# A change to a kernel

A Trainium2 kernel in raw Bass. Each change is traced through the code before it is run; then its result is given, and at the end why.

## The inputs

The reference program's inputs, by name, type and shape:

~~~text
x: float32 [50000, 128]
src: int32 [12500]
dst: int32 [12500]
edge_attr_64: float32 [12500, 64]
edge_type_3: int32 [12500]
edge_type_8: int32 [12500]
edge_weight: float32 [12500]
node_type_3: int32 [50000]
L0_gnn_Wq: float32 [128, 128]
L0_gnn_Wk: float32 [128, 128]
L0_gnn_Wv: float32 [128, 128]
L0_gnn_We: float32 [64, 128]
L0_gnn_gate: float32 [4]
L0_gnn_bias: float32 [128]
L1_gnn_W1: float32 [256, 256]
L1_gnn_b1: float32 [256]
L1_gnn_W2: float32 [256, 128]
L1_gnn_b2: float32 [128]
L2_gnn_weight: float32 [8, 128, 128]
L3_gnn_W_e: float32 [3, 128, 128]
L3_gnn_b_e: float32 [3, 128]
L3_gnn_W_n: float32 [3, 128, 512]
L3_gnn_b_n: float32 [3, 128]
~~~

## The kernel

This version passes the check below. Parts that the changes do not touch are left out, as marked.

~~~python
import itertools
from contextlib import ExitStack
import concourse.bass as bass
from concourse import mybir
F32 = mybir.dt.float32
BF16 = mybir.dt.bfloat16
I32 = mybir.dt.int32
ALU = mybir.AluOpType
ACT = mybir.ActivationFunctionType
AX_X = mybir.AxisListType.X
D = 128
R = 125
T = 4
C = R * T
EPS = 1e-5
TINY = 1e-16
BIG = 1e30
SKIP = 1 << 20
# ... lines 19 to 24 stand in the diff
    def __init__(self, eng, sem):
        self.eng, self.sem, self.k = eng, sem, 0
    def step(self, ins):
        ins.then_inc(self.sem, 1)
        self.k += 1
        self.eng.wait_ge(self.sem, self.k)
def gnn_kernel(nc, x, src, dst, srcP, dstP, eattrT, etype3, etype8, eweight, ntype3, ntypeP, Wq, Wk, Wv, We, gate,
               bias0, W1T, b1, W2, b2, Wr, WeT, beT, WnT, bn, ident_d, out):
    N, E = x.shape[0], src.shape[0]
    NC, EC = N // C, E // C
# ... lines 35 to 38 left out
    NT = WeT.shape[1]
# ... lines 40 to 50 left out
    slot_d = nc.dram_tensor("slot_d", [N, 1], I32).ap()
    ctx = ExitStack()
    with ctx:
        def sb(name, shape, dt=F32):
            return ctx.enter_context(nc.sbuf_tensor(name, shape, dt))
        def sem(name):
            return ctx.enter_context(nc.semaphore(name))
        def two(make, name, *a):
            return [make(f"{name}{i}", *a) for i in range(2)]
# ... lines 60 to 80 left out
        src_all, dst_all, nxt_all, last_all = (sb(n, [R, EC, T], I32) for n in ("src_all", "dst_all", "nxt_all", "last_all"))
# ... lines 82 to 87 left out
        fill = sb("fill", [R, N // R], I32)
        eid = sb("eid", [R, EC, T], I32)
        slot_all, ntd_all = sb("slot_all", [R, EC, T], I32), sb("ntd_all", [R, EC, T], I32)
# ... lines 91 to 98 stand in the diff
        G = 8
        bst = two(sb, "bst", [R, G * T, 6])
        msum, mdif, ve, seed, rst, nmr, tmp = (two(sb, n, [R, G * T]) for n in
                                                   ("msum", "mdif", "ve", "seed", "rst", "nmr", "tmp"))
        xs, xd = [sb(f"xs{i}", [R, T, D]) for i in range(3)], two(sb, "xd", [R, T, D])
        st, dt = sb("st", [D, R, T]), sb("dt", [D, R, T])
        stf, dtf = (a[:, :, :].rearrange("d p j -> d (p j)") for a in (st, dt))
        ea = two(sb, "ea", [ED + 1, C])
        same = two(sb, "same", [D, C])
        aux = two(sb, "aux", [D, C])
        rel = two(sb, "rel", [D, C], I32)
        off = two(sb, "off", [1, NT, C], BF16)
# ... lines 111 to 121 left out
        po = ctx.enter_context(nc.psum_tensor("po", [D, T * 512], F32))
        pa, pb, pc = (ctx.enter_context(nc.psum_tensor(n, [D, 512], F32)) for n in ("pa", "pb", "pc"))
        bank = [pt, None, None, None, None, pa, pb, pc]
        s_w, s_idx, s_slotrow, s_prep, s_scr, s_pe0, s_bp, s_const = map(
            sem, ("s_w", "s_idx", "s_slotrow", "s_prep", "s_scr", "s_pe0", "s_bp", "s_const"))
        s_fill, s_rdeg, s_rd, s_hs, s_last, s_turned, s_carry, s_before = map(
            sem, ("s_fill", "s_rdeg", "s_rd", "s_hs", "s_last", "s_turned", "s_carry", "s_before"))
        s_xin, s_res = two(sem, "s_xin"), two(sem, "s_res")
        s_read = sem("s_read")
        s_y0, s_ln, s_x1, s_x3, s_out = map(sem, ("s_y0", "s_ln", "s_x1", "s_x3", "s_out"))
        s_tx, s_xt, s_z, s_tr, s_rt = map(sem, ("s_tx", "s_xt", "s_z", "s_tr", "s_rt"))
        s_var, s_seed, s_logs = map(sem, ("s_var", "s_seed", "s_logs"))
# ... lines 134 to 150 stand in the diff
        @block.sync
        def _(sp):
            pm = lambda a: a.rearrange("(p t) -> p t", t=PM)
            sp.wait_ge(s_const, 1)
            sp.dma_start(src_all[:, :, :], srcP).then_inc(s_idx, 16)
# ... lines 156 to 171 left out
            def load_dense(d):
                sp.wait_ge(s_y0, at(d - 1))
                sp.dma_start(flat(xin[d % 2]), x_c[d]).then_inc(s_xin[d % 2], 16)
            def store_dense(d):
                sp.wait_ge(s_out, d + 1)
                sp.dma_start(out_c[d], flat(res[d % 2])).then_inc(s_res[d % 2], 16)
# ... lines 178 to 188 left out
            sp.dma_start(slot_d.rearrange("(p t) o -> p (t o)", p=R), fill[:, :]).then_inc(s_slotrow, 16)
# ... lines 190 to 192 left out
            def features0(c):
                b, q = c % 2, ph[0]
                sp.wait_ge(q["pA"], at(c - 1))
                sp.wait_ge(q["vE"], at(c - 1))
                sp.dma_start(ea[b][0:ED, :], eattrT[:, cols(c)]).then_inc(q["aux"][b], 16)
                sp.dma_start(ea[b][ED:ED + 1, :], eweight[0:1, cols(c)]).then_inc(q["aux"][b], 16)
                sp.dma_start(aux[b][:, :], to_all(start_d, c)).then_inc(q["aux"][b], 16)
            def store_sources0(c):
                b, q = c % 2, ph[0]
                sp.wait_ge(q["nS"], c + 1)
                sp.dma_start(rows(s_rows[0])[c], flat(so[b])).then_inc(q["stS"][b], 16)
            def store_targets0(c):
                b, q = c % 2, ph[0]
                sp.wait_ge(q["nD"], c + 1)
                sp.dma_start(rows(d_rows[0])[c], flat(do[b])).then_inc(q["stD"][b], 16)
            features0(0)
# ... lines 209 to 215 stand in the diff
                    sp.wait_ge(s_rd, 1)
                    sp.dma_start(row(rdeg_d), rdeg_p[:, :]).then_inc(s_rdeg, 16)
                if c >= 1:
                    store_sources0(c - 1)
                if c >= 2:
                    store_targets0(c - 2)
# ... lines 222 to 232 stand in the diff
                    if p < 2:
                        sp.wait_ge(ph[p]["stS"][b], (1 + p) * 16 * n)
                    sp.wait_ge(ph[p]["stD"][b], 16 * n)
            def rows1(c):
                b, q = c % 2, ph[1]
                sp.wait_ge(q["g"][b], (c // 2) * (16 * T))
                if c >= 3:
                    sp.wait_ge(s_ln, chain_of(block_of(1, c - 3)) + 1)
                sp.dma_start(flat(xs[c % 3]), rows(s_rows[0])[c]).then_inc(q["ld"][b], 16)
            def targets1(c):
                b, q = c % 2, ph[1]
                if c >= 2:
                    sp.wait_ge(s_ln, chain_of(block_of(1, c - 2)) + 1)
                sp.dma_start(flat(xd[b]), rows(d_rows[0])[c]).then_inc(q["aux"][b], 16)
                sp.dma_start(same[b][:, :], to_all(same_d, c)).then_inc(q["aux"][b], 16)
                sp.dma_start(aux[b][:, :], to_all(rdeg_d, c)).then_inc(q["aux"][b], 16)
            def store1(c):
                b, q = c % 2, ph[1]
                sp.wait_ge(q["nS"], c + 1)
                sp.dma_start(rows(s_rows[1])[c], flat(so[b])).then_inc(q["stS"][b], 16)
                sp.dma_start(rows(s_rows[2])[c], flat(so3[b])).then_inc(q["stS"][b], 16)
                sp.wait_ge(q["nD"], c + 1)
                sp.dma_start(rows(d_rows[1])[c], flat(do[b])).then_inc(q["stD"][b], 16)
            stored(0)
            sp.wait_ge(s_rdeg, 16)
            rows1(0)
            targets1(0)
# ... lines 260 to 274 stand in the diff
                sp.dma_start(flat(xs[b]), rows(s_rows[1])[c]).then_inc(q["ld"][b], 16)
            def relations2(c):
                b, q = c % 2, ph[2]
                sp.wait_ge(q["vM"], at((c - 1) * REL))
                sp.dma_start(rel[b][:, :], to_all(etype8, c)).then_inc(q["rl"][b], 16)
            def targets2(c):
                b, q = c % 2, ph[2]
                if c >= 2:
                    sp.wait_ge(s_ln, chain_of(block_of(2, c - 2)) + 1)
                sp.dma_start(flat(xd[b]), rows(d_rows[1])[c]).then_inc(q["aux"][b], 16)
                sp.dma_start(same[b][:, :], to_all(same_d, c)).then_inc(q["aux"][b], 16)
            def store2(c):
                b, q = c % 2, ph[2]
                sp.wait_ge(q["nD"], c + 1)
                sp.dma_start(rows(d_rows[2])[c], flat(do[b])).then_inc(q["stD"][b], 16)
# ... lines 290 to 292 left out
            targets2(0)
            sources2(1)
            relations2(1)
# ... lines 296 to 314 stand in the diff
                sp.wait_ge(q["tS"], at(c - 1))
                sp.wait_ge(q["pM"], at((c - 1) * NT))
                sp.dma_start(flat(xs[b]), rows(s_rows[2])[c]).then_inc(q["ld"][b], 16)
                sp.dma_start(off[b][:, :, :], off_d[:, cols(c)][None]).then_inc(q["ld"][b], 16)
            def targets3(c):
                b, q = c % 2, ph[3]
                sp.wait_ge(q["rd"], at(c - 1))
                sp.dma_start(flat(xd[b]), rows(d_rows[2])[c]).then_inc(q["aux"][b], 16)
                sp.dma_start(same[b][:, :], to_all(same_d, c)).then_inc(q["aux"][b], 16)
# ... lines 324 to 336 left out
        of_type = lambda t: slots[:, :, t, :]
        of_z = slots[:, :, NT, :]
        by_tile = lambda k: k[:, 0:C].rearrange("d (j p) -> d j p", j=T)
        bias_rows = bias_bc[:, :].unsqueeze(1).broadcast_to([R, T, D])
        @block.gpsimd
        def _(pool):
# ... lines 343 to 349 left out
            def gather(to, table, index, bound):
                return nc.gpsimd.indirect_dma_start(
                    out=to, out_offset=None, in_=table,
                    in_offset=bass.IndirectOffsetOnAxis(ap=index, axis=0),
                    bounds_check=bound, oob_is_err=False)
            def scatter(table, index, of):
# ... lines 356 to 365 stand in the diff
                gather(xd[b][:, j, :], x, dst_all[:, c, j:j + 1], N - 1).then_inc(q["g"][b], 16)
            def edge_bias(c):
                b, q = c % 2, ph[0]
                pool.wait_ge(q["g"][b], counted(c, 32 * T))
                pool.wait_ge(q["nS"], at(c - 1))
                pool.wait_ge(q["nF"], at(c - 1))
                nc.gpsimd.tensor_tensor(ysb[b][:, :, :], xs[b][:, :, :], bias_rows, ALU.add)
                nc.gpsimd.tensor_tensor(xdb[b][:, :, :], xd[b][:, :, :], bias_rows, ALU.add).then_inc(q["yb"], 1)
            def marks0(c):
                q = ph[0]
                for j in range(T):
                    scatter(slot_d, last_all[:, c, j:j + 1], eid[:, c, j:j + 1]).then_inc(q["sc"][c % 2], 16)
            pool.wait_ge(s_const, 2)
            pool.wait_ge(s_idx, 96)
# ... lines 380 to 387 stand in the diff
            pool.wait_ge(s_prep, 2)
# ... lines 389 to 433 stand in the diff
                for j in range(T):
                    gather(xs[b][:, j, :], d_rows[p - 1], slot_all[:, c, j:j + 1], E - 1).then_inc(q["g"][b], 16)
            def types2(c):
                for j in range(T):
                    gather(ntd_all[:, c, j:j + 1], ntype3, dst_all[:, c, j:j + 1], N - 1).then_inc(ph[2]["gi"][c % 2], 16)
            landed(2)
# ... lines 440 to 447 stand in the diff
            def results3(c):
                b, q = c % 2, ph[3]
                if c == 0:
                    for k in range(2):
                        pool.wait_ge(s_res[k], 16 * (NC // 2))
                pool.wait_ge(q["nD"], c + 1)
                for j in range(T):
                    scatter(out, last_all[:, c, j:j + 1], do[b][:, j, :]).then_inc(q["sc"][b], 16)
# ... lines 456 to 458 left out
            for c in range(EC):
                if there(c + 2):
# ... lines 461 to 464 left out
            for b in range(2):
                pool.wait_ge(ph[3]["sc"][b], 16 * T * ((EC + 1 - b) // 2))
        @block.vector
        def _(dve):
# ... lines 469 to 481 left out
            V.tensor_scalar(start_p[:, :], same_p[:, :], -1.0, BIG, ALU.add, ALU.mult).then_inc(s_prep, 1)
# ... lines 483 to 506 left out
            for part, p in ((bhi, 0), (bmid, 32), (blo, 64)):
                V.tensor_copy(ball[p:p + 1, :, :], part[p:p + 1, :, :])
                last = V.tensor_copy(bedge[p:p + 1, :, :], part[p:p + 1, NT:NT + 1, :].broadcast_to([1, T, D]))
            last.then_inc(s_bp, 1)
# ... lines 511 to 516 left out
            V.scalar_tensor_tensor(out=last_all[:, :, :], in0=more_all[:, :, :], scalar=float(SKIP), in1=dst_all[:, :, :],
                                   op0=ALU.mult, op1=ALU.add).then_inc(s_prep, 1)
# ... lines 519 to 524 left out
            def stats(y, s, g):
                for j in range(T):
                    last = V.bn_stats(bst[s][:, g * T + j, :], y[:, j, :])
                return last
            def variances(s, n, twice):
                g, both = slice(0, n * T), twice * T
                b_, ms, md, v, q = (a[s] for a in (bst, msum, mdif, ve, tmp))
                V.tensor_tensor(md[:, g], b_[:, g, 1], b_[:, g, 4], ALU.subtract)
                V.tensor_tensor(ms[:, g], b_[:, g, 1], b_[:, g, 4], ALU.add)
                step(V.tensor_tensor(v[:, g], b_[:, g, 2], b_[:, g, 5], ALU.add))
                step(V.scalar_tensor_tensor(out=q[:, g], in0=md[:, g], scalar=D / 4.0, in1=md[:, g], op0=ALU.mult, op1=ALU.mult))
                step(V.tensor_tensor(v[:, g], v[:, g], q[:, g], ALU.add))
                if twice:
                    last = V.tensor_scalar(v[:, 0:both], v[:, 0:both], 1.0 + EPS, D * EPS * EPS, ALU.mult, ALU.add)
                if n > twice:
                    last = V.tensor_scalar(v[:, both:n * T], v[:, both:n * T], D * EPS, None, ALU.add)
                last.then_inc(s_var, 1)
            seeds = itertools.count(1)
            def scales(s, n, done):
                g = slice(0, n * T)
                ms, v, e, r, t, m = (a[s] for a in (msum, ve, seed, rst, tmp, nmr))
                dve.wait_ge(s_seed, next(seeds))
                step(V.scalar_tensor_tensor(out=t[:, g], in0=e[:, g], scalar=-0.5 * ROOT, in1=e[:, g], op0=ALU.mult, op1=ALU.mult))
                step(V.tensor_tensor(t[:, g], t[:, g], v[:, g], ALU.mult))
                step(V.scalar_tensor_tensor(out=r[:, g], in0=t[:, g], scalar=1.5 * ROOT, in1=e[:, g], op0=ALU.add, op1=ALU.mult))
                V.scalar_tensor_tensor(out=m[:, g], in0=ms[:, g], scalar=-0.5, in1=r[:, g],
                                       op0=ALU.mult, op1=ALU.mult).then_inc(done, 1)
            def read(d):
                second, third = (0 <= d - k < NC for k in (LAG, 2 * LAG))
                m = d - 2 * LAG
# ... lines 555 to 568 stand in the diff
                last.then_inc(s_read, 1)
                dve.wait_ge(s_read, d + 1)
# ... lines 571 to 583 stand in the diff
            def scores(c):
                b, q = c % 2, ph[0]
                dve.wait_ge(q["eL"], c + 1)
                dve.wait_ge(q["aux"][b], counted(c, 48))
                V.tensor_tensor(score, score, pc[:, 0:C], ALU.max).then_inc(q["vL"], 1)
                dve.wait_ge(q["vL"], c + 1)
                step(scan(run, 0, aux[b][:, :], score, ALU.add, ALU.max))
                step(V.tensor_tensor(wb, run[:, 0, 0:C], aux[b][:, :], ALU.add))
# ... lines 592 to 599 left out
            def value_sums(c):
# ... lines 601 to 603 left out
                scan(run, 1, wb, wc, ALU.mult, ALU.add, on_from(run, 1)).then_inc(q["vA"], 1)
            def target_rows0(c, s):
                b, q = c % 2, ph[0]
                dve.wait_ge(q["pR"], c + 1)
                dve.wait_ge(q["yb"], c + 1)
                dve.wait_ge(q["nD"], c)
                dve.wait_ge(q["eN"], c + 1)
                step(V.reciprocal(den[:, :], den[:, :]))
                step(V.tensor_tensor(yd[:, :, :].rearrange("p j (h k) -> p (j h) k", h=H),
                                     pb[0:R, 0:T * D].rearrange("p (g k) -> p g k", k=HC),
                                     den[:, :].unsqueeze(2).broadcast_to([R, T * H, HC]), ALU.mult))
                V.tensor_tensor(yd[:, :, :], yd[:, :, :], xdb[b][:, :, :], ALU.add).then_inc(q["nF"], 1)
                dve.wait_ge(q["nF"], c + 1)
                return stats(yd, s, 7)
            scores(0)
            for c in range(EC):
                s = chain_of(2 * c) % 2
                q = ph[0]
                read(2 * c)
                measure(2 * c, s, (4, 0, 2))
                dve.wait_ge(q["yb"], c + 1)
                stats(ysb[c % 2], s, 6)
                if c >= 1:
                    target_rows0(c - 1, s)
                read(2 * c + 1)
                step(measure(2 * c + 1, s, (5, 1, 3)))
                variances(s, 8, 2)
                weight_sums(c)
                scales(s, 8, s_ln)
# ... lines 633 to 641 stand in the diff
                dve.wait_ge(q["aux"][b], counted(c, 48))
                dve.wait_ge(q["pR"], c)
                step(scan(run, 0, same[b][:, :], stf, ALU.mult, ALU.add, on_from(run, 0)))
                V.tensor_tensor(aggf, run[:, 0, 1:C + 1], aux[b][:, :], ALU.mult).then_inc(q["vA"], 1)
            def edge_rows1(c, s):
# ... lines 647 to 650 left out
                V.scalar_tensor_tensor(out=ys[:, :, :], in0=flat_bank(pa), scalar=0.0, in1=xs[c % 3][:, :, :],
                                       op0=ALU.max, op1=ALU.add)
                V.scalar_tensor_tensor(out=yd[:, :, :], in0=flat_bank(pb), scalar=0.0, in1=xd[b][:, :, :],
                                       op0=ALU.max, op1=ALU.add).then_inc(q["rd"], 1)
                dve.wait_ge(q["rd"], c + 1)
                stats(ys, s, 4)
                last = stats(yd, s, 5)
                step(last)
# ... lines 659 to 661 left out
            for c in range(EC):
                d = block_of(1, c)
                s = chain_of(d) % 2
                read(d)
                measure(d, s, (3, 0, 2))
                step(edge_rows1(c, s))
                variances(s, 6, 2)
# ... lines 669 to 674 stand in the diff
                dve.wait_ge(q["rl"][b], counted(c, 16))
                dve.wait_ge(q["pM"], c * REL)
# ... lines 677 to 679 left out
            def target_rows2(c, s):
# ... lines 681 to 683 left out
                step(V.tensor_tensor(yd[:, :, :], xd[b][:, :, :], flat_bank(pa), ALU.add))
                return stats(yd, s, 3)
# ... lines 686 to 688 left out
            for c in range(EC):
                b, q = c % 2, ph[2]
                d = block_of(2, c)
                s = chain_of(d) % 2
                dve.wait_ge(q["aux"][b], counted(c, 32))
                dve.wait_ge(q["pM"], (c + 1) * REL)
                dve.wait_ge(q["pR"], c)
                scan(run, 0, same[b][:, :], pb[:, 0:C], ALU.mult, ALU.add, on_from(run, 0)).then_inc(q["vA"], 1)
                if there(c + 1):
                    masks(c + 1, range(EARLY, REL))
                read(d)
                measure(d, s, (2, 0, 1))
                step(target_rows2(c, s))
                variances(s, 4, 1)
# ... lines 703 to 714 stand in the diff
                dve.wait_ge(q["aux"][b], counted(c, 32))
                dve.wait_ge(q["pR"], at(c - 1))
                for t in range(NT):
                    dve.wait_ge(q["eX"], c * NT + (t + 1))
                    scan(m, t, same[b][:, :], masked[:, t, :], ALU.mult, ALU.add,
                         before[:, t, C:C + 1]).then_inc(q["vA"], 1)
            def updated_rows(c):
                b, q = c % 2, ph[3]
                dve.wait_ge(q["pR"], c + 1)
                step(V.copy_predicated(of_type(0), bc(ntd_all[:, c, :]), of_type(1)))
                step(V.copy_predicated(of_type(0), bc(ntd2_all[:, c, :]), of_type(2)))
                dve.wait_ge(q["nD"], c)
                V.scalar_tensor_tensor(out=yd[:, :, :], in0=xd[b][:, :, :], scalar=2.0, in1=of_type(0),
                                       op0=ALU.mult, op1=ALU.add).then_inc(q["rd"], 1)
                dve.wait_ge(q["rd"], c + 1)
                step(stats(yd, b, 0))
            for b in range(2):
                dve.wait_ge(ph[2]["gi"][b], 16 * T * ((EC + 1 - b) // 2))
# ... lines 733 to 735 left out
            dve.wait_ge(s_out, NC)
# ... lines 737 to 745 left out
        def _(act):
            A = nc.scalar.activation
            seeds = itertools.count(1)
            def normalize(to, y, s, g):
                for j in range(T):
                    k = g * T + j
                    last = A(to[:, j, :], y[:, j, :], ACT.Identity, scale=rst[s][:, k:k + 1], bias=nmr[s][:, k:k + 1])
                return last
            def first_roots(s, n):
                k = next(seeds)
                act.wait_ge(s_var, k)
                A(seed[s][:, 0:n * T], ve[s][:, 0:n * T], ACT.Ln).then_inc(s_logs, 1)
                act.wait_ge(s_logs, k)
                A(seed[s][:, 0:n * T], seed[s][:, 0:n * T], ACT.Exp, scale=-0.5).then_inc(s_seed, 1)
# ... lines 760 to 773 stand in the diff
                    A(rt[:, :, :], by_tile(pt), ACT.Relu).then_inc(s_rt, 1)
# ... lines 775 to 780 stand in the diff
                act.wait_ge(q["tS"], c + 1)
                A(natural(st), by_tile(bank[k]), ACT.Copy).then_inc(q["eS"], 1)
# ... lines 783 to 785 left out
                A(natural(to), by_tile(bank[k]), func).then_inc(q["eD"], 1)
            def front0(c):
# ... lines 788 to 793 stand in the diff
            def weights0(c):
                q = ph[0]
# ... lines 796 to 804 left out
            def source_rows0(c, s):
                b, q = c % 2, ph[0]
                act.wait_ge(q["stS"][b], (c // 2) * 16)
                normalize(so[b], ysb[b], s, 6).then_inc(q["nS"], 1)
            def target_rows0(c, s):
                b, q = c % 2, ph[0]
                act.wait_ge(q["stD"][b], (c // 2) * 16)
                normalize(do[b], yd, s, 7).then_inc(q["nD"], 1)
# ... lines 813 to 823 stand in the diff
                if c < EC - 1:
                    evacuate_dense(2 * c)
                    weights0(c + 1)
                rows_of(2 * c + 1, s, (5, 1))
                source_rows0(c, s)
                if c >= 1:
                    target_rows0(c - 1, s)
                results_of(2 * c, s, 2)
                results_of(2 * c + 1, s, 3)
                if c < EC - 1:
# ... lines 834 to 842 stand in the diff
                b, q = c % 2, ph[1]
                d = block_of(1, c)
                k = chain_of(d)
                evacuate_dense(d - 2)
                if there(c + 1):
                    evacuate_sources(c + 1, 1, 7)
                    evacuate_targets(c + 1, 1, 7, dt, ACT.Copy)
                first_roots(k % 2, 6)
                act.wait_ge(s_ln, k + 1)
                rows_of(d, k % 2, (3, 0))
                act.wait_ge(q["stS"][b], (c // 2) * 32)
                normalize(so[b], ys, k % 2, 4)
                normalize(so3[b], ys, k % 2, 1).then_inc(q["nS"], 1)
# ... lines 856 to 861 stand in the diff
            for c in range(EC):
                b, q = c % 2, ph[2]
                d = block_of(2, c)
                k = chain_of(d)
                evacuate_dense(d - 2)
                if there(c + 2):
                    act.wait_ge(q["vM"], (c + 2) * REL)
                    evacuate_sources(c + 2, 2, 7)
                first_roots(k % 2, 4)
                act.wait_ge(s_ln, k + 1)
                rows_of(d, k % 2, (2, 0))
# ... lines 873 to 885 stand in the diff
                for t in range(NT):
                    act.wait_ge(q["pM"], c * NT + (t + 1))
                    act.wait_ge(q["vA"], at((c - 1) * NT + (t + 1)))
# ... lines 889 to 891 left out
            def results3(c):
                b, q = c % 2, ph[3]
                act.wait_ge(q["vN"], c + 1)
                act.wait_ge(q["sc"][b], (c // 2) * (16 * T))
                normalize(do[b], yd, b, 0).then_inc(q["nD"], 1)
# ... lines 897 to 908 left out
        def _(pe):
            mm = nc.tensor.matmul
            def turn(to, rows_):
                for j in range(T):
                    last = nc.tensor.transpose(tile_of(to, j), rows_[:, j, :], ident[0:R, 0:R])
# ... lines 914 to 919 left out
            def types(left, k, stop=True):
                for j in range(T):
                    last = mm(po[0:R, j * 512:j * 512 + NT * D], left(j), wnt[:, k, :, :].rearrange("k t d -> k (t d)"), start=False, stop=stop, skip_group_check=True)
                return last
            def product(to, left, right, stop=True):
                for j in range(T):
                    last = mm(to[0:R, j * D:(j + 1) * D], left(j), right, start=False, stop=stop and j == T - 1, skip_group_check=True)
# ... lines 927 to 931 left out
            for a in range(2):
                for k in range(2):
                    last = mm(po[:, a * D:(a + 1) * D], w1t[:, k, a * D:(a + 1) * D], w2[:, k, :], start=k == 0, stop=k == 1)
            last.then_inc(s_pe0, 1)
# ... lines 936 to 943 left out
            def dense_turns(d):
                first, second = (0 <= d - k < NC for k in (0, LAG))
                if second:
                    pe.wait_ge(s_x3, d - 2)
                    pe.wait_ge(s_xt, min(d, NC))
                    turn(pt, x3[(d - LAG) % 4]).then_inc(s_tr, 1)
                if first:
                    pe.wait_ge(s_x1, d + 1)
                    if second:
                        pe.wait_ge(s_rt, d - 2)
                    else:
                        pe.wait_ge(s_xt, d)
                    turn(pt, x1[d % 4]).then_inc(s_tx, 1)
            def dense_products(d):
                first, second = (0 <= d - k < NC for k in (0, LAG))
                if first or second:
                    pe.wait_ge(s_read, d + 3)
                    biased_slots(NT + 1)
                if second:
                    pe.wait_ge(s_rt, d - 2)
                    last = types(lambda j: rt[:, j, :], 0)
                if first:
                    pe.wait_ge(s_xt, d + 1)
                    for j in range(T):
                        last = mm(po[0:R, j * 512 + NT * D:(j + 1) * 512], xt[:, j, :], wab[:, 0, :], start=False, stop=True, skip_group_check=True)
                if first or second:
                    last.then_inc(s_z, 1)
            def front0(c):
                b, q = c % 2, ph[0]
                pe.wait_ge(q["g"][b], counted(c, 32 * T))
                pe.wait_ge(s_xt, at(2 * c - 2))
# ... lines 975 to 978 left out
                pe.wait_ge(q["aux"][b], counted(c, 48))
                pe.wait_ge(q["vL"], c)
                pe.wait_ge(q["eN"], at(c - 1))
# ... lines 982 to 990 left out
            def back0(c):
# ... lines 992 to 997 left out
                for j in range(T):
                    to = pc[0:R, C + j * H:C + (j + 1) * H] if j < T - 1 else pa[0:R, C:C + H]
                    last = mm(to, run_tile(run, 2, j), headsel[:, :], start=True, stop=True)
                last.then_inc(q["pR"], 1)
# ... lines 1002 to 1015 left out
            def turns1(c):
                b, q = c % 2, ph[1]
                pe.wait_ge(q["g"][b], counted(c, 16 * T))
                pe.wait_ge(q["aux"][b], counted(c, 48))
# ... lines 1020 to 1023 left out
            def products1(c):
                q = ph[1]
                pe.wait_ge(q["rd"], c)
                pe.wait_ge(q["eS"], c + 1)
                biased(pa)
                product(pa, lambda j: st[:, :, j], wab[:, 0, :])
# ... lines 1030 to 1035 stand in the diff
            products1(0)
            for c in range(EC):
                q = ph[1]
                pe.wait_ge(q["vA"], c + 1)
                product(pb, lambda j: agg[:, :, j], wab[:, 1, :]).then_inc(q["pR"], 1)
                d = block_of(1, c)
                dense_turns(d - 2)
                if there(c + 1):
                    turns1(c + 1)
                dense_products(d - 2)
                if there(c + 1):
                    products1(c + 1)
            def turns2(c):
                b, q = c % 2, ph[2]
                pe.wait_ge(q["g"][b], counted(c, 16 * T))
                pe.wait_ge(q["eS"], c)
                turn(pc, xs[b]).then_inc(q["tS"], 1)
            def relations2(c):
                q = ph[2]
                pe.wait_ge(q["vA"], c)
# ... lines 1056 to 1061 stand in the diff
            turns2(1)
            for c in range(EC):
                q = ph[2]
                pe.wait_ge(q["vA"], c + 1)
                pe.wait_ge(s_ln, chain_of(block_of(2, c) - 1) + 1)
                for j in range(T):
                    last = nc.tensor.transpose(pa[0:R, j * D:(j + 1) * D], run_tile(run, 0, j), ident[:, :])
                last.then_inc(q["pR"], 1)
                d = block_of(2, c)
                dense_turns(d - 2)
                if there(c + 1):
                    relations2(c + 1)
# ... lines 1074 to 1080 stand in the diff
                b, q = c % 2, ph[3]
                pe.wait_ge(q["g"][b], counted(c, 16 * T))
                pe.wait_ge(q["ld"][b], counted(c, 32))
# ... lines 1084 to 1086 left out
                for t in range(NT):
                    pe.wait_ge(q["eX"], at((c - 1) * NT + t + 1))
                    mm(bank[5 + t][:, 0:C], ones_bf[0:1, :], off[b][0:1, t, :], start=True, stop=False)
                    mm(bank[5 + t][:, 0:C], wet[:, t, :], stf, start=False, stop=True).then_inc(q["pM"], 1)
            def targets(c):
                b, q = c % 2, ph[3]
                pe.wait_ge(q["aux"][b], counted(c, 32))
                pe.wait_ge(q["eS"], c + 1)
                turn(pt, xd[b]).then_inc(q["tD"], 1)
            pe.wait_ge(s_rt, NC)
            pe.wait_ge(s_read, NC + 2 * LAG)
            messages(0)
            targets(0)
            for c in range(EC):
# ... lines 1101 to 1110 left out
                for k in range(NT):
                    pe.wait_ge(q["vA"], c * NT + (k + 1))
                    last = types(lambda j: run_tile(sums, k, j), 1 + k, stop=k == NT - 1)
                last.then_inc(q["pR"], 1)
# ... lines 1115 to 1143 left out
~~~

## The check

Each version is built for the chip and then run in the instruction-level simulator with its race detector on. The run must end, and the outputs must be finite and agree with the reference within bounds. A version can fail by a data race, a semaphore race, a deadlock, NaN or inf, wrong values, a read of memory that it has not written, or a refusal by the build. The simulator fills memory that was never written with NaN and refuses most reads of bytes that still belong to an earlier tile.

## Change 1, to the kernel above

~~~diff
--- before.py
+++ after.py
@@ -19,6 +19,7 @@
 ROOT = float(D) ** 0.5
 LAG = 3
 EARLY = 2
+GAP = 2
 def at(count):
     return max(count, 0)
 class Chain:
@@ -91,8 +92,7 @@
         xin = two(sb, "xin", [R, T, D])
         nt_all, nt2_all = sb("nt_all", [R, NC, T], I32), sb("nt2_all", [R, NC, T], I32)
         ntd2_all = sb("ntd2_all", [R, EC, T], I32)
-        y0, x1, x3 = ([sb(f"{n}_{i}", [R, T, D]) for i in range(4)] for n in ("y0", "x1", "x3"))
-        y1, sel = two(sb, "y1_", [R, T, D]), two(sb, "sel", [R, T, D])
+        y0, x1, x3, y1, sel = ([sb(f"{n}_{i}", [R, T, D]) for i in range(4)] for n in ("y0", "x1", "x3", "y1", "sel"))
         xt = sb("xt", [D, T, R])
         rt = sb("rt", [D, T, R])
         res = two(sb, "res", [R, T, D])
@@ -134,17 +134,18 @@
         s_chain = sem("s_chain")
         SINGLE = ("tS tD eS eD eL pA pB pR vA vE vL eX nS nD nF yb eN", "tS tD eS eD pR vA nS nD rd",
                   "tS eS pM pR vA vM nD", "tS tD eS eD pM pR vA eX vN nD rd")
-        PAIRS = ("aux g stS stD sc", "ld aux g gi stS stD", "ld aux rl g gi stD", "ld aux g sc")
+        PAIRS = ("aux g stS stD sc", "ld aux g stS stD", "ld aux rl g gi stD", "ld aux g sc")
         ph = [{**{k: sem(f"layer{n}_{k}") for k in SINGLE[n].split()},
                **{k: two(sem, f"layer{n}_{k}_") for k in PAIRS[n].split()}} for n in range(4)]
+        s_slot = [sem(f"layer1_slots_{i}") for i in range(4)]
         def counted(chunk, per):
             return ((chunk // 2) + 1) * per
         def there(c):
             return c < EC
         def block_of(p, c):
-            return 2 * EC + c if p == 1 else 3 * EC + c
+            return 2 * EC + GAP + c if p == 1 else 3 * EC + 2 * GAP + c
         def chain_of(d):
-            return d // 2 if d < 2 * EC else EC + 1 + (d - 2 * EC)
+            return d // 2 if d < 2 * EC else d - EC
         NLOADS = 15 + NT
         run_tile = lambda m, k, j: m[:, k, 1:C + 1].rearrange("d (p j) -> d p j", j=T)[:, :, j]
         block = ctx.enter_context(nc.Block())
@@ -209,7 +210,6 @@
             features0(1)
             for c in range(EC):
                 load_dense(2 * c + 2)
-                load_dense(2 * c + 3)
                 if there(c + 2):
                     features0(c + 2)
                 if c == 2:
@@ -222,11 +222,16 @@
                 for d in (2 * c - 8, 2 * c - 7):
                     if d >= 0:
                         store_dense(d)
+                load_dense(2 * c + 3)
             store_sources0(EC - 1)
             store_targets0(EC - 2)
             store_dense(2 * EC - 8)
             store_dense(2 * EC - 7)
+            load_dense(2 * EC + 2)
             store_targets0(EC - 1)
+            load_dense(2 * EC + 3)
+            for d in range(2 * EC, 2 * EC + GAP):
+                store_dense(d - 6)
             def stored(p):
                 for b in range(2):
                     n = (EC + 1 - b) // 2
@@ -260,15 +265,18 @@
             rows1(1)
             for c in range(EC):
                 d = block_of(1, c)
-                if there(c + 1):
-                    targets1(c + 1)
+                load_dense(d + 2)
                 if there(c + 2):
                     rows1(c + 2)
-                load_dense(d + 2)
+                if there(c + 1):
+                    targets1(c + 1)
                 if c >= 1:
                     store1(c - 1)
                     store_dense(d - 7)
             store1(EC - 1)
+            for d in range(block_of(1, EC - 1), block_of(1, EC - 1) + GAP):
+                load_dense(d + 3)
+                store_dense(d - 6)
             def sources2(c):
                 b, q = c % 2, ph[2]
                 sp.wait_ge(q["tS"], at(c - 1))
@@ -296,19 +304,19 @@
             sources2(2)
             for c in range(EC):
                 d = block_of(2, c)
-                if there(c + 1):
-                    targets2(c + 1)
                 if there(c + 3):
                     sources2(c + 3)
                 if d + 2 < NC:
                     load_dense(d + 2)
                 if there(c + 2):
                     relations2(c + 2)
+                if there(c + 1):
+                    targets2(c + 1)
                 if c >= 1:
                     store2(c - 1)
                 store_dense(d - 7)
             store2(EC - 1)
-            for d in range(NC - 7, NC):
+            for d in range(block_of(2, EC - 1) - 6, NC):
                 store_dense(d)
             def sources3(c):
                 b, q = c % 2, ph[3]
@@ -356,10 +364,6 @@
                 return nc.gpsimd.indirect_dma_start(
                     out=table, out_offset=bass.IndirectOffsetOnAxis(ap=index, axis=0),
                     in_=of, in_offset=None, bounds_check=N - 1, oob_is_err=False)
-            def add_bias(d):
-                pool.wait_ge(s_xin[d % 2], counted(d, 16))
-                pool.wait_ge(s_x1, at(d - 3))
-                nc.gpsimd.tensor_tensor(y0[d % 4][:, :, :], xin[d % 2][:, :, :], bias_rows, ALU.add).then_inc(s_y0, 1)
             def rows0(c, j):
                 b, q = c % 2, ph[0]
                 gather(xs[b][:, j, :], x, src_all[:, c, j:j + 1], N - 1).then_inc(q["g"][b], 16)
@@ -380,8 +384,6 @@
             for j in range(T):
                 rows0(0, j)
             pool.wait_ge(s_w, 16 * NLOADS)
-            add_bias(0)
-            add_bias(1)
             for j in range(T):
                 rows0(1, j)
             pool.wait_ge(s_slotrow, 16)
@@ -389,45 +391,38 @@
             for c in range(EC):
                 q = ph[0]
                 edge_bias(c)
-                add_bias(2 * c + 2)
                 if there(c + 2):
                     pool.wait_ge(q["yb"], c + 1)
                     pool.wait_ge(q["tD"], c + 1)
-                    for j in range(T // 2):
-                        rows0(c + 2, j)
-                add_bias(2 * c + 3)
-                if there(c + 2):
-                    for j in range(T // 2, T):
+                    for j in range(T):
                         rows0(c + 2, j)
                 marks0(c)
             def landed(p):
                 for b in range(2):
                     n = (EC + 1 - b) // 2
-                    if p == 1:
-                        pool.wait_ge(ph[0]["sc"][b], 16 * T * n)
                     pool.wait_ge(ph[p - 1]["stD"][b], 16 * n)
                     pool.wait_ge(ph[p - 1]["g"][b], (32 if p == 1 else 16) * T * n)
             def slots1(c):
                 for j in range(T):
-                    gather(slot_all[:, c, j:j + 1], slot_d, src_all[:, c, j:j + 1], N - 1).then_inc(ph[1]["gi"][c % 2], 16)
+                    gather(slot_all[:, c, j:j + 1], slot_d, src_all[:, c, j:j + 1], N - 1).then_inc(s_slot[c % 4], 16)
             def rows1(c):
                 b, q = c % 2, ph[1]
-                pool.wait_ge(q["gi"][b], counted(c, 16 * T))
+                pool.wait_ge(s_slot[c % 4], (c // 4 + 1) * 16 * T)
                 pool.wait_ge(q["ld"][b], counted(c, 16))
                 for j in range(T):
                     gather(xs[c % 3][:, j, :], d_rows[0], slot_all[:, c, j:j + 1], E - 1).then_inc(q["g"][b], 16)
+            for b in range(2):
+                pool.wait_ge(ph[0]["sc"][b], 16 * T * ((EC + 1 - b) // 2))
+            for c in range(4):
+                slots1(c)
             landed(1)
-            slots1(0)
             rows1(0)
-            slots1(1)
-            slots1(2)
             rows1(1)
             for c in range(EC):
-                add_bias(block_of(1, c) + 2)
                 if there(c + 2):
                     rows1(c + 2)
-                if there(c + 3):
-                    slots1(c + 3)
+                if there(c + 4):
+                    slots1(c + 4)
             def updated(p, c):
                 b, q = c % 2, ph[p]
                 pool.wait_ge(q["ld"][b], counted(c, 16 if p == 2 else 32))
@@ -440,8 +435,6 @@
             updated(2, 0)
             updated(2, 1)
             for c in range(EC):
-                if block_of(2, c) + 2 < NC:
-                    add_bias(block_of(2, c) + 2)
                 if there(c + 2):
                     updated(2, c + 2)
                 types2(c)
@@ -555,14 +548,14 @@
                 if second or third:
                     dve.wait_ge(s_z, d - 2)
                 if second:
-                    dve.wait_ge(s_x3, at(d - 4))
-                    last = V.scalar_tensor_tensor(out=y1[(d - LAG) % 2][:, :, :], in0=of_z, scalar=0.0,
+                    dve.wait_ge(s_x3, at(d - 6))
+                    last = V.scalar_tensor_tensor(out=y1[(d - LAG) % 4][:, :, :], in0=of_z, scalar=0.0,
                                                   in1=x1[(d - LAG) % 4][:, :, :], op0=ALU.max, op1=ALU.add)
                 if third:
                     step(V.copy_predicated(of_type(0), bc(nt_all[:, m, :]), of_type(1)))
                     step(V.copy_predicated(of_type(0), bc(nt2_all[:, m, :]), of_type(2)))
-                    dve.wait_ge(s_out, at(m - 1))
-                    last = V.scalar_tensor_tensor(out=sel[m % 2][:, :, :], in0=x3[m % 4][:, :, :], scalar=2.0, in1=of_type(0),
+                    dve.wait_ge(s_out, at(m - 3))
+                    last = V.scalar_tensor_tensor(out=sel[m % 4][:, :, :], in0=x3[m % 4][:, :, :], scalar=2.0, in1=of_type(0),
                                                   op0=ALU.mult, op1=ALU.add)
                 elif not second:
                     last = V.memset(before_p[0:1, 0:1], 0.0)
@@ -571,13 +564,22 @@
             def measure(d, s, groups):
                 first, second, third = groups
                 if 0 <= d < NC:
+                    dve.wait_ge(s_xin[d % 2], counted(d, 16))
+                    dve.wait_ge(s_x1, at(d - 3))
+                    V.tensor_tensor(y0[d % 4][:, :, :], xin[d % 2][:, :, :], bias_rows, ALU.add).then_inc(s_y0, 1)
                     dve.wait_ge(s_y0, d + 1)
                     last = stats(y0[d % 4], s, first)
                 if 0 <= d - LAG < NC:
-                    last = stats(y1[(d - LAG) % 2], s, second)
+                    last = stats(y1[(d - LAG) % 4], s, second)
                 if 0 <= d - 2 * LAG < NC:
-                    last = stats(sel[(d - 2 * LAG) % 2], s, third)
+                    last = stats(sel[(d - 2 * LAG) % 4], s, third)
                 return last
+            def only_dense(d):
+                s = chain_of(d) % 2
+                read(d)
+                step(measure(d, s, (2, 0, 1)))
+                variances(s, 4, 1)
+                scales(s, 4, s_ln)
             def scan(m, k, data0, data1, op0, op1, start=None):
                 return V.tensor_tensor_scan(m[:, k, 1:C + 1], data0, data1, m[:, k, 0:1] if start is None else start, op0, op1)
             on_from = lambda m, k: m[:, k, C:C + 1]
@@ -633,9 +635,15 @@
                 value_sums(c)
                 if there(c + 1):
                     scores(c + 1)
-            step(target_rows0(EC - 1, EC % 2))
-            variances(EC % 2, 8, 2)
-            scales(EC % 2, 8, s_ln)
+            for d in range(2 * EC, 2 * EC + GAP):
+                s = chain_of(d) % 2
+                read(d)
+                last = measure(d, s, (4, 0, 2))
+                if d == 2 * EC:
+                    last = target_rows0(EC - 1, s)
+                step(last)
+                variances(s, 8, 2)
+                scales(s, 8, s_ln)
             def source_sums1(c):
                 b, q = c % 2, ph[1]
                 dve.wait_ge(q["eS"], c + 1)
@@ -669,6 +677,8 @@
                 if there(c + 1):
                     source_sums1(c + 1)
                 scales(s, 6, s_ln)
+            for d in range(block_of(1, EC), block_of(1, EC) + GAP):
+                only_dense(d)
             def masks(c, relations):
                 b, q = c % 2, ph[2]
                 dve.wait_ge(q["eS"], c + 1)
@@ -703,12 +713,8 @@
                 if there(c + 2):
                     masks(c + 2, range(EARLY))
                 scales(s, 4, s_ln)
-            for d in range(NC, NC + 2 * LAG):
-                s = chain_of(d) % 2
-                read(d)
-                step(measure(d, s, (2, 0, 1)))
-                variances(s, 4, 1)
-                scales(s, 4, s_ln)
+            for d in range(block_of(2, EC), NC + 2 * LAG):
+                only_dense(d)
             def message_sums(c):
                 b, q = c % 2, ph[3]
                 m, before = (run, run2) if b == 0 else (run2, run)
@@ -760,14 +766,14 @@
             def rows_of(d, s, groups):
                 first, second = groups
                 if 0 <= d - LAG < NC:
-                    normalize(x3[(d - LAG) % 4], y1[(d - LAG) % 2], s, second).then_inc(s_x3, 1)
+                    normalize(x3[(d - LAG) % 4], y1[(d - LAG) % 4], s, second).then_inc(s_x3, 1)
                 if 0 <= d < NC:
                     normalize(x1[d % 4], y0[d % 4], s, first).then_inc(s_x1, 1)
             def results_of(d, s, third):
                 m = d - 2 * LAG
                 if 0 <= m < NC:
                     act.wait_ge(s_res[m % 2], (m // 2) * 16)
-                    normalize(res[m % 2], sel[m % 2], s, third).then_inc(s_out, 1)
+                    normalize(res[m % 2], sel[m % 4], s, third).then_inc(s_out, 1)
             def evacuate_dense(d):
                 if 0 <= d - LAG < NC:
                     act.wait_ge(s_tr, d - 2)
@@ -775,6 +781,13 @@
                 if 0 <= d < NC:
                     act.wait_ge(s_tx, d + 1)
                     A(xt[:, :, :], by_tile(pt), ACT.Copy).then_inc(s_xt, 1)
+            def only_dense(d):
+                k = chain_of(d)
+                evacuate_dense(d - 2)
+                first_roots(k % 2, 4)
+                act.wait_ge(s_ln, k + 1)
+                rows_of(d, k % 2, (2, 0))
+                results_of(d, k % 2, 1)
             natural = lambda a: a[:, :, :].rearrange("d p j -> d j p")
             def evacuate_sources(c, p, k):
                 q = ph[p]
@@ -788,6 +801,8 @@
                 q = ph[0]
                 evacuate_sources(c, 0, 0)
                 evacuate_targets(c, 0, 0, dt, ACT.Copy)
+            def slopes0(c):
+                q = ph[0]
                 act.wait_ge(q["pA"], c + 1)
                 act.wait_ge(q["vE"], c)
                 A(score, pc[:, 0:C], ACT.Copy, scale=0.2).then_inc(q["eL"], 1)
@@ -813,11 +828,14 @@
             nc.scalar.preload_act_table_set("natural_log_exp_and_others")
             act.wait_ge(s_w, 16 * NLOADS)
             front0(0)
+            slopes0(0)
             weights0(0)
             front0(1)
             for c in range(EC):
                 s = chain_of(2 * c) % 2
                 first_roots(s, 8)
+                if there(c + 1):
+                    slopes0(c + 1)
                 act.wait_ge(s_ln, c + 1)
                 rows_of(2 * c, s, (4, 0))
                 sums0(c)
@@ -834,9 +852,15 @@
                     evacuate_dense(2 * c + 1)
                 if there(c + 2):
                     front0(c + 2)
-            first_roots(EC % 2, 8)
-            act.wait_ge(s_ln, EC + 1)
-            target_rows0(EC - 1, EC % 2)
+            for d in range(2 * EC, 2 * EC + GAP):
+                k = chain_of(d)
+                evacuate_dense(d - 2)
+                first_roots(k % 2, 8)
+                act.wait_ge(s_ln, k + 1)
+                if d == 2 * EC:
+                    target_rows0(EC - 1, k % 2)
+                rows_of(d, k % 2, (4, 0))
+                results_of(d, k % 2, 2)
             evacuate_sources(0, 1, 7)
             evacuate_targets(0, 1, 7, dt, ACT.Copy)
             for c in range(EC):
@@ -856,6 +880,8 @@
                 act.wait_ge(q["stD"][b], (c // 2) * 16)
                 normalize(do[b], yd, k % 2, 5).then_inc(q["nD"], 1)
                 results_of(d, k % 2, 2)
+            for d in range(block_of(1, EC), block_of(1, EC) + GAP):
+                only_dense(d)
             evacuate_sources(0, 2, 7)
             act.wait_ge(ph[2]["vM"], REL)
             evacuate_sources(1, 2, 7)
@@ -873,13 +899,8 @@
                 act.wait_ge(q["stD"][b], (c // 2) * 16)
                 normalize(do[b], yd, k % 2, 3).then_inc(q["nD"], 1)
                 results_of(d, k % 2, 1)
-            for d in range(NC, NC + 2 * LAG):
-                k = chain_of(d)
-                evacuate_dense(d - 2)
-                first_roots(k % 2, 4)
-                act.wait_ge(s_ln, k + 1)
-                rows_of(d, k % 2, (2, 0))
-                results_of(d, k % 2, 1)
+            for d in range(block_of(2, EC), NC + 2 * LAG):
+                only_dense(d)
             def messages3(c):
                 q = ph[3]
                 evacuate_sources(c, 3, 0)
@@ -1030,6 +1051,9 @@
                 pe.wait_ge(q["eD"], c + 1)
                 biased(pb)
                 product(pb, lambda j: dt[:, :, j], wab[:, 0, :], stop=False)
+            for d in range(2 * EC, 2 * EC + GAP):
+                dense_turns(d - 2)
+                dense_products(d - 2)
             pe.wait_ge(ph[0]["eN"], EC)
             pe.wait_ge(ph[0]["nF"], EC)
             turns1(0)
@@ -1056,6 +1080,9 @@
                 for r in range(REL):
                     pe.wait_ge(q["vM"], c * REL + (r + 1))
                     mm(pb[:, 0:C], wr[:, r, :], masked[:, r, :], start=r == 0, stop=r == REL - 1).then_inc(q["pM"], 1)
+            for d in range(block_of(1, EC), block_of(1, EC) + GAP):
+                dense_turns(d - 2)
+                dense_products(d - 2)
             pe.wait_ge(ph[1]["rd"], EC)
             turns2(0)
             relations2(0)
@@ -1074,7 +1101,7 @@
                 if there(c + 2):
                     turns2(c + 2)
                 dense_products(d - 2)
-            for d in range(NC, NC + 2 * LAG):
+            for d in range(block_of(2, EC), NC + 2 * LAG):
                 dense_turns(d - 2)
                 dense_products(d - 2)
             def messages(c):
~~~

### Trace

1. Diff in order.
- `GAP = 2`.
- `y1`, `sel` go from two to four tiles.
- `ph[1]["gi"]` is replaced by `s_slot[0..3]`.
- `block_of` and `chain_of` are shifted.
- SP: second `load_dense` moved to the loop end, gap loads and stores added, layer 1 and 2 orders permuted.
- Pool: `add_bias` removed, slot gathers moved before `landed(1)`.
- DVE: `read` waits relaxed, `y0` written in `measure`, `only_dense` and gap loops added.
- ACT: `slopes0` split out and moved, gap loops added.
- PE: gap loops of `dense_turns` / `dense_products`.

2. Numbering. The old tail began at NC right after block 4·EC-1, so NC = 4·EC. DVE `read` now covers 0..2EC-1, gap 2EC and 2EC+1, layer 1 2EC+2..3EC+1, gap 3EC+2 and 3EC+3, layer 2 3EC+4..NC+3, tail NC+4 and NC+5. That is NC+6 reads, equal to `pe.wait_ge(s_read, NC + 2 * LAG)`. Chains: 0..EC-1, then `d - EC` gives EC at 2EC, EC+1, EC+2 and so on, one `scales` each, so every `s_ln >= k + 1` has exactly its producer.

3. PE and ACT dense numbering. PE uses `d - 2`: gap 2EC-2 and 2EC-1, layer 1 2EC..3EC-1, gap 3EC and 3EC+1, layer 2 3EC+2..NC+1, tail NC+2 and an empty NC+3. `s_z` reaches NC+3, and read(NC+5) asks for NC+3. ACT evacuations: the `c < EC - 1` branch ends at 2EC-3, and the gap continues at 2EC-2. No block is skipped or repeated.

4. Loads. Phase 0 ends with 2EC (start of the last trip) and 2EC+1 (its end), then 2EC+2 and 2EC+3. Layer 1 loads 2EC+4..3EC+3, its gap `d + 3` = 3EC+4 and 3EC+5, layer 2 from 3EC+6 up to NC-1. Each waits `s_y0 >= d-1`, so block d-2 has left `xin[d % 2]`, and `s_xin` has one load in flight per parity.

5. Stores. The phase 0 loop ends at 2EC-9, then 2EC-8, 2EC-7, gap 2EC-6, 2EC-5. Layer 1 (c ≥ 1) stores 2EC-4..3EC-6, gap 3EC-5, 3EC-4, layer 2 3EC-3..NC-4, and the final range starts at NC+3-6 = NC-3. Complete.

6. Can SP and DVE lock in phase 0? DVE trip c needs load(2c+1), the last item of SP trip c-1, which waits `s_y0 >= 2c`, given by `measure(2c-1)`. Among the items before it are `features0(c+1)` (`pA >= c`, `vE >= c`), `nS >= c-1`, `nD >= c-2` and stores 2c-10, 2c-9; these name chunk c-1 or older. ACT `results_of` of trip c-1 already gives `s_out` for block 2c-7. No cycle in the printed lines.

7. Phase 0 tail. load(2EC+2) needs `measure(2EC)`, whose load precedes it. `store_targets0(EC-1)` needs `nD = EC`, which ACT gives at gap d = 2EC after `s_ln >= EC+1`; DVE reaches that chain without load(2EC+2). `results_of(2EC)` needs `res` of block 2EC-8, stored before load(2EC+2). Closed.

8. Layer 1 order. DVE `source_sums1(c+1)` needs `targets1(c+1)`, now behind load(d+2), which waits `measure(d)`, earlier in that DVE trip, and behind `rows1(c+2)`, which waits the gather of chunk c and `s_ln` of chunk c-1. Both are already on their way. In layer 2, DVE trip c begins by waiting for `targets2(c)`, at SP trip c-1 behind load of d_{c-1}+2, `tS >= c+1` and `vM >= c*REL`. PE issued `turns2(c)` at its trip c-2, and masks of chunk c-1 finish in DVE trip c-2. For c = 1, `vM >= 0` or the prelude's masks suffice. Closed.

9. Gap 1. Load 3EC+4 waits `measure(3EC+2)`, load 3EC+5 waits `measure(3EC+3)`; their inputs were loaded in the last two layer 1 trips. `results_of(3EC+3)` writes block 3EC-3 and needs store 3EC-5, behind load 3EC+4 only. PE `dense_products(3EC+1)` needs `s_read >= 3EC+4`, the second gap read. PE then meets layer 2's `s_ln >= chain_of(3EC+3)+1`, which DVE and ACT can finish from work already issued.

10. Four-deep tiles. `y1[(d-3)%4]` last held block d-7; its reader increments `s_x3` to d-6, exactly the wait. `sel[m%4]` last held m-4; `s_out >= m-3` matches. Did the stricter old wait also guard the read of `x3[m%4]`? `s_z >= d-2` means products(d-3), after PE waited `s_x3 >= d-5` for block d-6 = m. Guarded. All four users, including `results_of`, index modulo 4.

11. `y0` on DVE. It waits `s_xin`, and `s_x1 >= d-3` frees the slot of block d-4. The write is followed by `dve.wait_ge(s_y0, d + 1)`, so `bn_stats` is not a bare same-engine read after write. The Trainium skill says the DRAIN does not make that safe; the semaphore does. Both inputs and the output are fp32 SBUF from partition 0. Is `bias_bc` ready for DVE? `scores(0)` waits `eL >= 1`, which ACT gives after `act.wait_ge(s_w, 16 * NLOADS)`. Ordered even if the unseen DVE preamble has no such wait.

12. `slopes0`. ACT order stays weights0(c), slopes0(c+1), weights0(c+1). Formerly slopes of c+1 blocked ACT before `rows_of(2c)`, and still does, so `pA` for c+1 cannot newly sit behind `s_x1 >= 2c+1`. It gained only `first_roots`, whose `s_var` precedes `scores(c+1)` on DVE. Question: can PE `back0(c)` write `pc[0:R, C+...]` while ACT now reads `pc[:, 0:C]` later? The old order put that ACT read before `s_seed`, hence before `value_sums(c)`; this edge is gone. DVE itself reads `pc` in `scores(c+1)` after `value_sums(c)`, so the passing kernel needs an edge from `vL` to those matmuls, and `vL` follows `eL`, covering ACT as well. The waits at lines 992-997 are left out, so this remains the least certain place.

13. Statistics slots. The phase 0 gap uses groups (4,0,2) and 7 with n = 8; ACT uses (4,0), 2 and 7. Groups 5, 6 and, at 2EC+1, 7 hold older finite numbers that nothing normalizes. `only_dense` uses (2,0,1) on both engines, with `twice` = 1 on DVE. `rst[s]` is rewritten only after `s_seed` of chain k, which ACT issues behind its chain k-2 reads on a strict FIFO.

14. Slots. `slots1(c+4)` is issued after `rows1(c)` passed `s_slot[c%4] >= (c//4+1)*64`, so two batches never share an unresolved wait. Chunks 0..3 follow the full `sc` waits, so the scatters to `slot_d` have landed. With `add_bias` gone, `rows0(c+2)` keeps its `yb` and `tD` waits, and layer gathers keep `ld`. Semaphores grow by two, near 130 of the 256 on the core, of which some are reserved.

15. Space. Four extra [125, 4, 128] fp32 tiles cost 8 KiB per partition; the full total cannot be formed from printed lines.

16. Weighing. Block, chain, load, store and semaphore counts meet at every boundary, and no cycle appears. The riskiest new access is the later ACT read of `pc` in `slopes0`, closed by `eL` before `vL` if PE waits on `vL`; the new `y0` write is closed by `s_x1 >= d-3` and `s_y0`. The forecast is a pass, with a bank conflict on `pc` as the leading alternative.

Verdict before the run: it passes the check (chance of passing: 79 in 100).

### Result

The version passed the check. It also gave the right result on a Trainium2 chip.

## Why change 1 passed

A near version failed with a semaphore race:

~~~text
SemaphoreRace: Pool (I-2561) waits for semaphore $177 layer1_gi_0 >= 64, which can be met by Pool (I-2510) (incremented it to 16), Pool (I-2513) (incremented it to 32), Pool (I-2516) (incremented it to 48), Pool (I-2519) (incremented it to 64) and also by Pool (I-2534) (incremented it to 80), Pool (I-2537) (incremented it to 96), Pool (I-2540) (incremented it to 112), Pool (I-2543) (incremented it to 128): on hardware the wait may pass after either.
~~~

From that version to this one:

~~~diff
--- before.py
+++ after.py
@@ -135,7 +135,8 @@
         SINGLE = ("tS tD eS eD eL pA pB pR vA vE vL eX nS nD nF yb eN", "tS tD eS eD pR vA nS nD rd",
                   "tS eS pM pR vA vM nD", "tS tD eS eD pM pR vA eX vN nD rd")
-        PAIRS = ("aux g stS stD sc", "ld aux g gi stS stD", "ld aux rl g gi stD", "ld aux g sc")
+        PAIRS = ("aux g stS stD sc", "ld aux g stS stD", "ld aux rl g gi stD", "ld aux g sc")
         ph = [{**{k: sem(f"layer{n}_{k}") for k in SINGLE[n].split()},
                **{k: two(sem, f"layer{n}_{k}_") for k in PAIRS[n].split()}} for n in range(4)]
+        s_slot = [sem(f"layer1_slots_{i}") for i in range(4)]
         def counted(chunk, per):
             return ((chunk // 2) + 1) * per
@@ -404,8 +405,8 @@
             def slots1(c):
                 for j in range(T):
-                    gather(slot_all[:, c, j:j + 1], slot_d, src_all[:, c, j:j + 1], N - 1).then_inc(ph[1]["gi"][c % 2], 16)
+                    gather(slot_all[:, c, j:j + 1], slot_d, src_all[:, c, j:j + 1], N - 1).then_inc(s_slot[c % 4], 16)
             def rows1(c):
                 b, q = c % 2, ph[1]
-                pool.wait_ge(q["gi"][b], counted(c, 16 * T))
+                pool.wait_ge(s_slot[c % 4], (c // 4 + 1) * 16 * T)
                 pool.wait_ge(q["ld"][b], counted(c, 16))
                 for j in range(T):
~~~

The place most easily broken is the new front load of slot gathers. `for c in range(4): slots1(c)` now issues four batches of 64 (4 gathers × 16) before `rows1(0)` waits.

The near version counted them on `ph[1]["gi"][c % 2]`. Chunks 0 and 2 both raised `layer1_gi_0`: I-2510 to I-2519 brought it to 64 and I-2534 to I-2543 to 128. The wait `>= 64` could therefore be met by increments of either batch, as the message says. By the Trainium skill's DMA rule, two DMAs in flight on one semaphore can satisfy the earlier wait before the earlier data has landed. `rows1(0)` could then use stale `slot_all`; that harm on the chip is not run.

Here `s_slot[c % 4]` gives chunks 0 to 3 one semaphore each, and `pool.wait_ge(s_slot[c % 4], (c // 4 + 1) * 16 * T)` asks for that chunk's total. Later, trip c issues `slots1(c + 4)` after `rows1(c)` has waited on the same semaphore.

The kernel before the change kept two semaphores safely: `slots1(2)` came after `rows1(0)`, and each `slots1(c + 3)` after `rows1(c + 2)`, hence after `rows1(c + 1)`, the last wait on its parity.

The trace in hindsight. The forecast was right, and step 14 holds the deciding argument: "two batches never share an unresolved wait". It closes exactly the near version's fault, though step 16 ranked `pc` and `y0` as riskier.

Step 8 is false at "For c = 1, `vM >= 0`": SP trip 0 runs `relations2(2)`, whose wait is `at((c - 1) * REL)` = REL. The prelude masks of chunk 0 still have to supply it.

Step 13's list "Groups 5, 6 and, at 2EC+1, 7" omits groups 1 and 3, also stale under `(4, 0, 2)`; nothing normalizes them.

Step 12 rested on left-out PE waits and inferred an edge from the passing kernel; step 11 leaned on `s_w`, whose loads are unprinted, and step 15 formed no total. The clean run shows no race on `pc` or `bias_bc` and a build that fits.

To carry over. When a change issues DMA batches further ahead, count how many batches can be outstanding on each semaphore at each wait, the prelude included; each wait needs a semaphore that no later batch can raise before it passes, unless that batch is ordered after the increments the wait counts.
